# A change to a kernel

A Trainium2 kernel in Tile. Each change is traced through the code before it is run; then its result is given, and at the end why.

## The inputs

From the reference program:

~~~python
kernel_name = 'mk_adaln_ffn_d4_seqx_r4_280c99'
~~~

The reference program's inputs, by name, type and shape:

~~~text
x: float32 [32, 64, 512]
itok_B_1_198: int32 [32]
itok_B_0_7: int32 [32]
itok_B_0_6: int32 [32]
itok_Bx257_0_4111: int32 [32, 257]
itok_B_37_3939: int32 [32]
L0_cond_weights: float32 [200, 64, 64]
L0_ffn_ln1_w: float32 [512]
L0_ffn_ln2_w: float32 [512]
L0_ffn_kv_d_w: float32 [512, 128]
L0_ffn_q_d_w: float32 [512, 128]
L0_ffn_k_u_w: float32 [128, 256]
L0_ffn_v_u_w: float32 [128, 512]
L0_ffn_q_u_w: float32 [128, 256]
L0_ffn_rope_k_w: float32 [512, 256]
L0_ffn_rope_q_w: float32 [128, 256]
L0_ffn_o_w: float32 [512, 512]
L0_ffn_sh_gate: float32 [512, 256]
L0_ffn_sh_up: float32 [512, 256]
L0_ffn_sh_down: float32 [256, 512]
L0_ffn_r_gate: float32 [7, 512, 256]
L0_ffn_r_up: float32 [7, 512, 256]
L0_ffn_r_down: float32 [7, 256, 512]
L0_ffn_router_w: float32 [512, 7]
L0_ffn_router_b: float32 [7]
L1_cond_weights: float32 [8, 64, 64]
L1_ffn_gate_w: float32 [32, 512]
L1_ffn_gate_b: float32 [32]
L1_ffn_w_gate: float32 [32, 512, 256]
L1_ffn_b_gate: float32 [32, 256]
L1_ffn_w_up: float32 [32, 512, 256]
L1_ffn_b_up: float32 [32, 256]
L1_ffn_w_down: float32 [32, 256, 512]
L1_ffn_b_down: float32 [32, 512]
L2_cond_W: float32 [512, 512]
L2_cond_A: float32 [8, 16, 512]
L2_cond_Bm: float32 [8, 512, 16]
L2_cond_scalings: float32 [8]
L2_ffn_gamma: float32 [512]
L2_ffn_beta: float32 [512]
L2_ffn_mu: float32 [512, 16, 128]
L2_ffn_scale: float32 [1]
L2_ffn_W1: float32 [16, 512, 128]
L2_ffn_b1: float32 [16, 128]
L2_ffn_W2: float32 [16, 128, 512]
L2_ffn_b2: float32 [16, 512]
L3_cond_Wq: float32 [512, 512]
L3_cond_Wk: float32 [256, 512]
L3_cond_Wv: float32 [256, 512]
L3_cond_Wo: float32 [512, 512]
L3_cond_q_norm_scale: float32 [64]
L3_cond_k_norm_scale: float32 [64]
L3_cond_k_blocks: float32 [4112, 4, 16, 64]
L3_cond_v_blocks: float32 [4112, 4, 16, 64]
L3_ffn_weight: float32 [512, 512]
L3_ffn_bias: float32 [512]
~~~

## The kernel

This version passes the check below. Parts that the changes do not touch are left out, as marked.

~~~python
from contextlib import ExitStack
from functools import partial
from types import SimpleNamespace
import numpy as np
import concourse.bass as bass
import concourse.tile as tile
from concourse import mybir
F32 = mybir.dt.float32
BF16 = mybir.dt.bfloat16
F16 = mybir.dt.float16
I32 = mybir.dt.int32
U32 = mybir.dt.uint32
# ... lines 13 to 15 left out
PSUM = bass.MemoryType.PSUM
DRAM = bass.MemoryType.DRAM
P = 128
B, T, D = 32, 64, 512
NT = B * T // P
N = B * T
NEG = -1.0e30
MAGIC = 12582912.0
# ... lines 24 to 26 left out
WB = 4
# ... lines 28 to 36 left out
LEAD = 3
# ... lines 38 to 48 left out
NK = KB * BLK
CH = NK // 3
_GROUPS = ("cst", "cst01", "cst3", "cst1", "cst1s")
def _spread():
    sel, at = [], FIXED1 * 320 // P
# ... lines 54 to 119 left out
def _chunks(w):
    c = w.shape[0] // P
    return w.reshape(c, P, w.shape[1]).transpose(1, 0, 2)
def _layout(i):
    a = {}
    for k, group in _consts().items():
        a[k] = np.concatenate(list(group.values()), 1)
# ... lines 127 to 130 left out
    a["cond0"] = np.stack((c0[:, 0], c0[:, 1, ::-1]), 1).reshape(NT, 2).T
    a["cond1"] = i["itok_B_0_7"].reshape(NT, 2).T
    a["adapt"] = i["itok_B_0_6"].reshape(1, B)
    a["kvlen2"] = i["itok_B_37_3939"].reshape(NT, 2).T
    a["kvlen"] = i["itok_B_37_3939"].reshape(1, B)
    a["table"] = i["itok_Bx257_0_4111"]
    a["wc0"] = i["L0_cond_weights"].reshape(-1, 64)
    a["wc1"] = i["L1_cond_weights"].reshape(-1, 64)
    a["ln1"] = i["L0_ffn_ln1_w"].reshape(4, P).T
    a["ln2"] = i["L0_ffn_ln2_w"].reshape(4, P).T
    a["w_lat"] = np.concatenate([_chunks(i["L0_ffn_kv_d_w"]), _chunks(i["L0_ffn_q_d_w"])], 2)
# ... lines 142 to 144 left out
    a["w_kr"] = _chunks(i["L0_ffn_rope_k_w"])
    v = i["L0_ffn_v_u_w"].reshape(P, 8, 2, 32)
    a["w_v"] = v.transpose(0, 2, 1, 3).reshape(P, D)
    a["w_o"] = _chunks(i["L0_ffn_o_w"])
    a["w_sh"] = np.concatenate([_chunks(i["L0_ffn_sh_gate"]), _chunks(i["L0_ffn_sh_up"])], 2)
    a["w_shd"] = _chunks(i["L0_ffn_sh_down"])
    a["w_r0"] = _chunks(i["L0_ffn_router_w"])
    a["b_r0"] = i["L0_ffn_router_b"].reshape(1, E0)
    def experts(gate, up, down, *more):
        e = gate.shape[0]
        g = gate.reshape(e, 4, P, 256).transpose(0, 2, 1, 3).reshape(e * P, 1024)
        u = up.reshape(e, 4, P, 256).transpose(0, 2, 1, 3).reshape(e * P, 1024)
        d = down.reshape(e, 2, P, D).transpose(0, 2, 1, 3).reshape(e * P, 1024)
        more = [m.reshape(e, 2, P).transpose(0, 2, 1).reshape(e * P, 2) for m in more]
        return np.concatenate([g, u, d, *more], 1)
    a["w_e0"] = experts(i["L0_ffn_r_gate"], i["L0_ffn_r_up"], i["L0_ffn_r_down"])
    a["w_r1"] = _chunks(i["L1_ffn_gate_w"].T)
    a["b_r1"] = i["L1_ffn_gate_b"].reshape(E1, 1)
    a["w_e1"] = experts(
        i["L1_ffn_w_gate"], i["L1_ffn_w_up"], i["L1_ffn_w_down"], i["L1_ffn_b_gate"], i["L1_ffn_b_up"]
# ... lines 165 to 171 stand in the diff
    a["beta"] = i["L2_ffn_beta"].reshape(1, D)
    a["scale2"] = i["L2_ffn_scale"].reshape(1, 1)
    a["mu"] = _chunks(i["L2_ffn_mu"].reshape(D, 2048))
    a["mu_s"] = i["L2_ffn_mu"].reshape(D, 2048).T
    a["w1"] = i["L2_ffn_W1"].reshape(16, 4, P, P).transpose(2, 1, 0, 3).reshape(P, 4, 2048)
    a["b1"] = i["L2_ffn_b1"].reshape(1, 2048)
# ... lines 178 to 182 left out
    a["w_q3"] = _chunks(wq.T)
    a["w_kv3"] = _chunks(np.concatenate([i["L3_cond_Wk"], i["L3_cond_Wv"]], 0).T)
    a["w_o3"] = _chunks(i["L3_cond_Wo"].T.reshape(2, 2, 2, 64, D).transpose(0, 2, 1, 3, 4).reshape(D, D))
# ... lines 186 to 191 left out
    a["w_i8"] = _chunks(i["L3_ffn_weight"])
    a["bias3"] = i["L3_ffn_bias"].reshape(1, D)
    return {k: np.ascontiguousarray(v) for k, v in a.items()}
class Ordered:
    def __init__(self, g, engine):
        self.g, self.engine = g, engine
    def __getattr__(self, name):
        issue = getattr(self.engine, name)
        def ordered(*args, **kw):
            ins = issue(*args, **kw)
# ... lines 202 to 204 left out
class Prog:
    def __init__(self, tc, a, ctx):
        self.tc, self.nc, self.a = tc, tc.nc, a
        self.const = ctx.enter_context(tc.tile_pool(name="const", bufs=1))
        self.dram = ctx.enter_context(tc.tile_pool(name="scratch", bufs=1, space=DRAM))
# ... lines 210 to 217 left out
    def constants(self, pool, group, later=False, **kw):
        if kw:
            n = self.a[group].shape[1]
# ... lines 221 to 224 left out
        at = 0
# ... lines 226 to 228 left out
    def c(self, name):
        return self.named[name]
    def load_x(self, pool, src, i, bufs, later=False, eng=None):
# ... lines 232 to 234 left out
    def dma(self, out, in_, eng=None, later=True):
        ins = (eng or self.nc.sync).dma_start(out=out, in_=in_)
        if later:
            self.tc.keep_in_program_order(ins)
# ... lines 239 to 255 left out
    def pin(self, ins):
        self.tc.keep_in_program_order(ins)
    def first(self, at, ins):
        if at == 0:
            self.pin(ins)
    def stream(self, name):
        return self.dram.tile([N, D], F32, name=name)
# ... lines 263 to 272 left out
    def load_bcast(self, pool, name, dt=F32, parts=P, eng=None, later=False):
        n = self.a[name].shape[1]
        t = pool.tile([parts, n], dt, name=f"bc_{name}")
        self.dma(t, self.a[name][0].partition_broadcast(parts), eng, later)
        return t
# ... lines 278 to 290 left out
    def gather(self, out, src, idx, bound=None, later=False):
        kw = {} if bound is None else dict(bounds_check=bound, oob_is_err=False)
        ins = self.nc.gpsimd.indirect_dma_start(
            out=out, out_offset=None, in_=src, in_offset=bass.IndirectOffsetOnAxis(ap=idx, axis=0), **kw
        )
        if later:
            self.tc.keep_in_program_order(ins)
    def transpose4(self, ps, pool, src, name, scale=None, bufs=None, keep=None, pin=False):
        nc = self.nc
        tp = ps.tile([P, 4, P], F32, name="tp", tag="tp", **({} if bufs is None else dict(bufs=bufs)))
# ... lines 301 to 310 left out
    def power(self, pool, src, which, name, pin=False):
        out = pool.tile(list(src.shape), F32, name=name)
        ins = self.nc.gpsimd.tensor_tensor(out, src, self.c(which)[:, : src.shape[1]], ALU.pow)
# ... lines 314 to 316 left out
    def rms_scaled(self, pool, src, name, pin=False):
# ... lines 318 to 340 left out
def layer0(g, w3, pool3):
    tc, nc, a = g.tc, g.nc, g.a
    with ExitStack() as ctx:
# ... lines 344 to 348 left out
        with ExitStack() as c1:
            wp = c1.enter_context(tc.tile_pool(name="l0w", bufs=1))
# ... lines 351 to 375 left out
            bank = ps.tile([P, 512], F32, name="tok", tag="tok", bufs=1)
# ... lines 377 to 409 left out
        w3["sb"] = ctx.enter_context(tc.tile_pool(name="l3p", bufs=1))
# ... lines 411 to 414 left out
class Shared:
    def __init__(self, g):
        self.g, self.ctx = g, ExitStack()
        self.pool = self.ctx.enter_context(
            g.tc.tile_pool(name="shared", bufs=1, side="right", reuse_waits="tile")
# ... lines 420 to 422 left out
    def pieces(self, sb, ps, todo, x):
        nc, w = self.g.held, self.w
        gus, sgs, ys, acts = {}, {}, {}, {}
        def up(i, q):
# ... lines 427 to 457 left out
class Front:
    def __init__(self, g, sb, ps, w, br, ln2, at, m, x, other, xs, shared):
        self.shared = shared
        self.g, self.sb, self.ps, self.w, self.br, self.ln2 = g, sb, ps, w, br, ln2
        self.at, self.m, self.x, self.other, self.xs = at, m, x, other, xs
# ... lines 463 to 470 left out
    def turn(self, src, dst, act, scale=None):
        nc = self.g.nc
        tp = self.ps.tile([P, 4, P], F32, name="tp", tag="one")
        for c in range(4):
            self.pe.transpose(tp[:, c, :], src[:, c * P : (c + 1) * P], self.g.ident)
        if scale is not None:
            nc.vector.tensor_tensor(dst, tp, scale.unsqueeze(2).to_broadcast([P, 4, P]), ALU.mult)
        elif act:
            nc.scalar.copy(dst, tp)
        else:
            nc.vector.tensor_copy(dst, tp)
# ... lines 482 to 488 left out
        g, nc, sb = self.g, self.g.nc, self.sb
# ... lines 490 to 533 left out
        g, nc, pe, sb, w = self.g, self.g.nc, self.pe, self.sb, self.w
# ... lines 535 to 573 left out
    def scores(self, i):
        g, nc, sb = self.g, self.g.nc, self.sb
        qT, kT = self.take(i, "qT", "kT")
        s = sb.tile([P, 16, 64], F32, name="s")
        mask = g.c("causal").unsqueeze(1).to_broadcast([P, 4, 64])
        for rr in range(2):
            sp = self.ps.tile([P, 2, D], F32, name="sp", tag="big", bufs=2)
            for r2 in range(2):
                q0 = 32 * (2 * rr + r2)
                for c in range(4):
                    for b in range(2):
                        cols = slice(64 * b, 64 * b + 64)
# ... lines 586 to 629 left out
        for odd in range(2):
# ... lines 631 to 648 left out
        nc, sb = self.g.nc, self.sb
# ... lines 650 to 655 left out
    def scaled(self, i):
# ... lines 657 to 706 left out
    def up(self, i, quarters):
# ... lines 708 to 743 left out
    def tail(self):
# ... lines 745 to 775 left out
        self.scaled(c)
        self.down_rows(a)
        self.up(b, (0,))
# ... lines 779 to 781 left out
        self.up(b, (1,))
# ... lines 783 to 789 left out
        self.up(b, (2, 3))
# ... lines 791 to 793 left out
        self.up(c, (0, 1, 2))
# ... lines 795 to 797 left out
        self.up(c, (3,))
# ... lines 799 to 803 left out
def ffn(g, sb, ps, xT, wg, wu, wd, act, bias):
    nc = g.nc
    gu = ps.tile([P, 4, P], F32, name="gu", tag="mm")
    for j, wj in enumerate((wg, wu)):
        for ic in range(2):
            for c in range(4):
                nc.tensor.matmul(
                    gu[:, 2 * j + ic, :], wj[:, c, ic * P : (ic + 1) * P], xT[:, c, :], start=c == 0, stop=c == 3
# ... lines 812 to 819 left out
def l0_expert(g, sb, hT, gate, up, bias):
    nc = g.nc
    sg = sb.tile(list(gate.shape), F32, name="sg")
    nc.scalar.activation(sg, gate, AF.Sigmoid)
    nc.vector.scalar_tensor_tensor(sg, gate, 0.125, sg, ALU.mult, ALU.mult)
# ... lines 825 to 835 stand in the diff
    nc.vector.tensor_tensor(hT, up_, ga, ALU.mult)
class Moe:
    ranked = False
    def __init__(self, g, ctx, keep, E, K, caps, V, wname, wlen, act, scale, bias=None):
        self.g, self.keep, self.E, self.K, self.caps, self.V = g, keep, E, K, caps, V
        self.C = caps[0]
        self.wname, self.wlen, self.act, self.scale = wname, wlen, act, scale
        self.bias = bias
        tc = g.tc
        self.tiles = sum(caps) // P
        self.rows = g.stream(f"rows{E}")
        self.ys = g.ys[E]
        self.slot = g.const.tile([P, NT, K], I32, name=f"slot{E}")
# ... lines 849 to 855 left out
        self.stok = keep.tile([P, self.tiles], I32, name=f"stok{E}")
        self.wp = ctx.enter_context(tc.tile_pool(name=f"ew{E}", bufs=WB - 1, reuse_waits="tile"))
        self.wts, self.bds = {}, {}
# ... lines 859 to 867 left out
        ):
            at = 0
            for k, size in enumerate(sizes):
                col = 0
                while col < size:
# ... lines 873 to 876 left out
                    parts[at // P].append((k, col, row, n))
# ... lines 878 to 883 left out
    def weights(self, e, behind=False):
        if e < self.E and e not in self.wts:
            pool = self.more if e % WB == WB - 1 else self.wp
            t = pool.tile([P, self.wlen], F32, name="wt")
            if behind:
                self.g.pin(self.g.nc.vector.memset(t[0:1, 0:1], 0.0))
            self.ask_weights(t, e)
            self.wts[e] = t
# ... lines 892 to 898 stand in the diff
        self.g.dma(t, self.g.a[self.wname][e * P : (e + 1) * P, :])
    def ask_bias(self, t, e):
        self.g.dma(t, self.g.a[self.bias][e].partition_broadcast(P))
    def limit(self, sb, hot):
        return float(self.C)
    def begin(self, sb, bank, at):
        nc, iota = self.g.nc, self.g.c("iota")[:, 0 : self.E]
        self.bank, self.at = bank, at
# ... lines 907 to 909 left out
    def mark(self, sb, sl, slot, ov, i, n, tiles, bufs=1):
        nc, iota, K = self.g.nc, self.g.c("iota"), self.K
        ai = sb.tile([P, n, K], I32, name=f"ai{n}")
# ... lines 913 to 915 left out
        row = sb.tile([P, n, K], F32, name=f"row{n}")
        nc.vector.scalar_tensor_tensor(row, tl, -float(P), sl, ALU.mult, ALU.add)
# ... lines 918 to 921 left out
        for o, w, v in ((a_, tiles, tl), (b_, P, row)):
            nc.vector.tensor_tensor(
                o, iota[:, 0:w].unsqueeze(1).to_broadcast([P, n * K, w]),
                v.rearrange("p n k -> p (n k)").unsqueeze(2).to_broadcast([P, n * K, w]), ALU.is_equal,
# ... lines 926 to 938 left out
    def put(self, sb, i, n):
# ... lines 940 to 942 left out
        shape = [P, n, K, E]
        hot = sb.tile(shape, F32, name=f"hot{n}")
        nc.vector.tensor_tensor(
            hot, g.c("iota")[:, 0:E].unsqueeze(1).unsqueeze(1).to_broadcast(shape),
            fi.unsqueeze(3).to_broadcast(shape), ALU.is_equal,
# ... lines 948 to 953 left out
        at = self.at[:, 0 : n * E].rearrange("p (n e) -> p n e", n=n)
# ... lines 955 to 987 left out
    def ready(self, ctx):
        self.xp = ctx.enter_context(self.g.tc.tile_pool(name=f"ex{self.E}", bufs=8, reuse_waits="tile"))
        self.more = ctx.enter_context(self.g.tc.tile_pool(name=f"em{self.E}", bufs=1, reuse_waits="tile"))
# ... lines 991 to 1002 left out
    def beyond(self):
# ... lines 1004 to 1008 left out
        with tc.If(n > 0), ExitStack() as ctx:
# ... lines 1010 to 1024 left out
            stok = sb.tile([P, V], I32, name="vtok")
# ... lines 1026 to 1028 left out
            for i in range(NT):
                fi, place = self.chosen[:, i, :], self.place[:, i, :]
                hot = sb.tile([P, K, E], F32, name="vhot")
                nc.vector.tensor_tensor(
                    hot, iota[:, 0:E].unsqueeze(1).to_broadcast([P, K, E]),
                    fi.unsqueeze(2).to_broadcast([P, K, E]), ALU.is_equal,
# ... lines 1035 to 1043 left out
                if isinstance(cap, float):
# ... lines 1045 to 1049 left out
                ai = sb.tile([P, 1, K], I32, name="vai")
                nc.vector.tensor_copy(ai, at)
                d = sb.tile([P, K], F32, name="vd")
                nc.vector.scalar_tensor_tensor(d, a0, float(self.tiles * P), own, ALU.add, ALU.subtract)
# ... lines 1054 to 1065 left out
            eid = sb.tile([P, V], F32, name="eid")
            nc.vector.tensor_reduce(eid, past, AX.X, ALU.add)
            nc.vector.tensor_scalar(eid, eid, float(E - 1), None, ALU.min)
            if self.bias:
                each = sb.tile([P, V], I32, name="eidi")
                nc.vector.tensor_copy(each, eid)
# ... lines 1072 to 1078 stand in the diff
                xT = g.transpose4(ps, sb, xr, "vxT", self.scale)
                wg, wu, wd, bias = self.parts(wt)
                y = ffn(g, sb, ps, xT, wg, wu, wd, self.act, bias)
                yo = sb.tile([P, D], F32, name="vyo", bufs=2)
                if self.bias:
                    bd = sb.tile([P, D], F32, name="vbd", bufs=1)
                    g.gather(bd, g.a[self.bias], each[:, t : t + 1])
                    nc.vector.tensor_tensor(yo, y, bd, ALU.add)
                else:
                    g.evac(yo, y)
                r = (self.tiles + t) * P
                nc.sync.dma_start(out=self.ys[r : r + P, :], in_=yo)
    def starts(self, start):
        self.g.nc.vector.tensor_scalar(start, start, float(P), -float(self.C), ALU.mult, ALU.add)
    def parts(self, wt):
        return (
            wt[:, 0:1024].rearrange("p (c f) -> p c f", c=4), wt[:, 1024:2048].rearrange("p (c f) -> p c f", c=4),
            wt[:, 2048:3072].rearrange("p (c f) -> p c f", c=2), wt[:, 3072:] if self.wlen > 3072 else None,
        )
    def run(self, xs, per_tile):
# ... lines 1099 to 1104 left out
        with ExitStack() as ctx:
# ... lines 1106 to 1116 left out
            def turn(t):
                tp = ps.tile([P, 4, P], F32, name="tp", tag="tp")
                for c in range(4):
                    follow(nc.tensor.transpose(tp[:, c, :], xrs[t][:, c * P : (c + 1) * P], g.ident))
                for u, col, row, n in self.of_unit[t]:
                    if u not in xTs:
                        xTs[u] = sb.tile([P, 4, most], F32, name="xT", bufs=3)
                    out, src = xTs[u][:, :, col : col + n], tp[:, :, row : row + n]
                    if self.scale is None:
                        g.evac(out, src)
                    else:
                        nc.vector.tensor_tensor(
                            out, src, self.scale.unsqueeze(2).to_broadcast([P, 4, n]), ALU.mult
                        )
            def into(u, ic):
# ... lines 1132 to 1144 left out
                kw = dict(bias=None) if bias is None else dict(bias=bias[:, ic::2], bufs=2)
                self.act(g, sb, hTs[e][:, ic, at : at + n], *gu, **kw)
            def out_of(t):
# ... lines 1148 to 1155 left out
                yo = sb.tile([P, D], F32, name="yo", bufs=4)
                if self.bias:
                    for e, _, row, n in self.of_expert[t]:
                        r = slice(row, row + n)
                        nc.vector.tensor_tensor(yo[r], y[r], self.bds[e][r], ALU.add)
                else:
                    g.evac(yo, y)
                nc.sync.dma_start(out=self.ys[t * P : (t + 1) * P, :], in_=yo)
# ... lines 1164 to 1167 left out
            while turned < tiles_to(0):
                turn(turned)
# ... lines 1170 to 1172 left out
            for u in range(len(self.units)):
# ... lines 1174 to 1180 left out
                for ic in range(2):
                    for _ in into(u, ic):
                        if turned < tiles_to(u + 1):
                            turn(turned)
# ... lines 1185 to 1196 left out
                        self.weights(FIXED1)
            while done < self.tiles:
                out_of(done)
                done += 1
            if isinstance(per_tile, Side):
                per_tile.finish()
# ... lines 1203 to 1210 stand in the diff
        def fetch(pool, i, bufs):
# ... lines 1212 to 1225 stand in the diff
        return combined
class Ranked(Moe):
    ranked = True
    def begin(self, sb, ps):
        nc, g = self.g.nc, self.g
        nc.vector.memset(self.pre[:, 0], 0.0)
        self.iota = sb.tile([P, P, K1], F16, name="iota16", bufs=1)
        nc.vector.tensor_copy(self.iota, g.c("iota").unsqueeze(2).to_broadcast([P, P, K1]))
        self.table = ps.tile([TC1, P], F32, name="table", bufs=1)
        self.tok = self.keep.tile([TC1, P], F32, name="tokens1")
        self.room = self.keep.tile([P, 2, E1], F32, name="room1")
        self.widx = self.keep.tile([P, E1], I32, name="widx1")
        self.each = self.keep.tile([P, E1], I32, name="each1")
        self.fixed = self.keep.tile([P, FIXED1 * 320 // P], I32, name="fixed1")
# ... lines 1240 to 1246 left out
    def put(self, sb, ps, i, n, at):
# ... lines 1248 to 1250 left out
        new = lambda name, shape, dt, bufs: sb.tile([P, 4] + shape, dt, name=name, bufs=bufs)[:, 0:n]
# ... lines 1252 to 1254 left out
        shape = [P, n, E, K]
        nc.vector.tensor_tensor(
            hot, self.iota[:, 0:E].unsqueeze(1).to_broadcast(shape), fh.unsqueeze(2).to_broadcast(shape), ALU.is_equal
# ... lines 1258 to 1264 left out
        before = ps.tile([P, 4, E], F32, name="at", bufs=1)[:, 0:n]
# ... lines 1266 to 1270 left out
        nc.vector.tensor_tensor(
            rank.rearrange("p n k e -> p n e k"), hot, before.unsqueeze(3).to_broadcast(shape), ALU.mult
# ... lines 1273 to 1277 left out
        row = new("row", [K], F16, 2)
# ... lines 1279 to 1284 left out
        for o, w, v in ((a_, TC1, tl), (b_, P, row)):
            to = [P, n, w, K]
# ... lines 1287 to 1299 left out
    def softmax(self):
        nc, gates, vals = self.g.held, self.gates, self.vals
        shape = [P, NT, K1]
# ... lines 1303 to 1313 left out
        for o, cols, which in (
            (fixed[:, 0:2], slice(0, P), slice(0, 64, 32)), (fixed[0:64, 2:3], slice(0, 64), slice(64, 65)),
            (fixed[64:P, 2:5], slice(0, 64), slice(1, 96, 32)), (fixed[0:64, 3:5], slice(64, P), slice(1, 64, 32)),
        ):
            nc.tensor.matmul(o, tok[:, cols], ident[0:TC1, which], start=True, stop=True)
        nc.vector.tensor_copy(self.fixed, fixed)
    def rank(self, sb, ps, follow):
# ... lines 1321 to 1323 left out
        work = sb.tile([P, D], F32, name="yo", bufs=4)
# ... lines 1325 to 1327 left out
        bank = ps.tile([P, D], F32, name="y", tag="y")
        tot, nth, room = bank[:, 0:32], bank[:, 32:64], bank[:, 64:128]
        n = self.tiles - FIXED1 * 320 // P
        lists, table = bank[0:TC1, 128:256], bank[:, 256 : 256 + n]
# ... lines 1332 to 1353 left out
        for k, ((to, row, rows), j) in enumerate(todo):
# ... lines 1355 to 1365 left out
    def slots(self, sb, i, n):
        nc, K, E = self.g.nc, self.K, self.E
        shape = [P, n * K, E]
# ... lines 1369 to 1375 left out
        at = sb.tile([P, n * K], F32, name="slotf", bufs=1)
# ... lines 1377 to 1397 left out
class Bridge:
    def __init__(self, g, xs, shared):
        self.g, self.xs, self.shared, self.ctx = g, xs, shared, ExitStack()
        self.pool = self.ctx.enter_context(
            g.tc.tile_pool(name="bridge", bufs=1, side="right", reuse_waits="tile")
# ... lines 1403 to 1430 left out
class Mixed:
    def __init__(self, g, sb, ps, wp, m, before, bridge, wr, br, xs):
        self.g, self.sb, self.ps, self.wp, self.m, self.before = g, sb, ps, wp, m, before
        self.bridge, self.wr, self.br, self.xs = bridge, wr, br, xs
        self.yk, self.c, self.cT, self.parts, self.rp = {}, {}, {}, {}, {}
        self.late = []
    def fetch(self, s):
# ... lines 1438 to 1440 left out
        self.yk[s] = [self.sb.tile([P, D], F32, name="yk", bufs=K0 * (LEAD + 1)) for _ in range(K0)]
        for k, yk in enumerate(self.yk[s]):
# ... lines 1443 to 1448 left out
        for k, yk in enumerate(self.yk.pop(s)):
# ... lines 1450 to 1461 left out
    def turn(self, s):
        nc, c = self.g.held, self.c.pop(s)
        tp = self.ps.tile([P, 4, P], F32, name="tp", bufs=1)
        for cc in range(4):
            nc.tensor.transpose(tp[:, cc, :], c[:, cc * P : (cc + 1) * P], self.g.ident)
        self.cT[s] = self.sb.tile([P, 4, P], F32, name="cT", bufs=2)
        nc.scalar.copy(self.cT[s], tp)
# ... lines 1469 to 1480 left out
    def run(self):
# ... lines 1482 to 1544 left out
        for engine in ("tensor", "vector", "scalar", "vector", "scalar"):
# ... lines 1546 to 1550 left out
        assert not puts and not pieces and not self.late, puts
        m.end(self.ps)
        next(gates, None)
def layer1(g, bridge, combined, beside, w2):
    tc, nc, a = g.tc, g.nc, g.a
    with ExitStack() as ctx:
# ... lines 1557 to 1560 left out
        with ExitStack() as c1:
            wp = c1.enter_context(tc.tile_pool(name="l1w", bufs=1, reuse_waits="tile"))
            sb = c1.enter_context(tc.tile_pool(name="l1sb", bufs=3, reuse_waits="tile"))
            ps = c1.enter_context(tc.tile_pool(name="l1ps", bufs=2, space=PSUM, reuse_waits="tile"))
            wr = g.load(wp, "w_r1")
            br = wp.tile([P, 1], F32, name="br1")
            nc.vector.memset(br, 0.0)
            g.dma(br[0:E1, :], a["b_r1"])
            m.begin(sb, ps)
            Mixed(g, sb, ps, wp, m, combined.moe, bridge, wr, br, xs).run()
            bridge.close()
        for k in ("first", "pool"):
# ... lines 1573 to 1576 left out
                m.slots(sb, i - 3, 4)
            if i >= NT:
                w2["sb"], w2["ps"] = sb, ps
                next(beside, None)
        combined = m.run(xs, ahead)
        m.beyond()
# ... lines 1583 to 1602 stand in the diff
    sp = w["ps"].tile([P, 1], F32, name="sp2", tag="y")
# ... lines 1604 to 1611 stand in the diff
        if e >= 2:
            m = mus.pop(e - 2)
            nc.scalar.activation(m, m, AF.Square, accum_out=cs[:, e - 2 : e - 1])
        if e < 16:
            mus[e] = sb.tile([P, D], F32, name="mus", bufs=2)
# ... lines 1617 to 1628 stand in the diff
        pool = lambda name, bufs, **kw: ctx.enter_context(
            tc.tile_pool(name=name, bufs=bufs, reuse_waits="tile", **kw)
        )
        wp = pool("l2w", 1)
        sb = pool("l2sb", 1)
        s2 = pool("l2s2", 2)
        ps = pool("l2ps", 2, space=PSUM)
        xs, xb = g.stream("x2"), g.stream("x2b")
        x = [combined(sb, 0, 4)]
        lora = Lora(g, w, sb, s2, ps, x[0], 0)
        lora.turn()
        for k in ("gamma", "beta"):
# ... lines 1641 to 1647 stand in the diff
        norm = l2_norm_pieces(g, w, sb, s2, yp, nc.vector)
        lora = Lora(g, w, sb, s2, ps, x[1], 1)
# ... lines 1650 to 1656 stand in the diff
        for k in ("w2", "b2"):
            w[k] = g.load(wp, k, nc.scalar, True)
        w["bias3"] = g.load_bcast(wp, "bias3", eng=nc.scalar, later=True)
        xnT, nn = g.transpose4(ps, s2, xn[0], "xnT2"), xn[1]
        xn = l2_norm(g, w, sb, s2, yp)
        last = None
        rows = cache_rows(g, sb, w3)
        for i in range(NT + 1):
            soft = Softmaxes(g, w, sb, s2, ps, xnT) if i < NT else None
            mix = Mix(g, w, sb, s2, ps, x[i - 1], *last) if last else None
# ... lines 1667 to 1670 left out
            if len(x) < NT:
                t, adds = combined.fetch(sb, i + 2, 4)
                x.append(t)
            if mix and not soft:
                mix.turn(0)
                mix.turn(1)
            if soft:
                for q in range(4):
                    soft.logits(q)
                    if mix and q < 2:
                        mix.turn(q)
# ... lines 1682 to 1686 left out
            if i == 0:
                z = Mix(g, w, sb, s2, ps, None, None, None, xnT, nn, None)
            else:
                z = mix if mix.z is None else None
            early = soft and mix and not z
            lora = Lora(g, w, sb, s2, ps, x[i + 1], i + 1) if mix and i + 1 < NT else None
# ... lines 1693 to 1699 stand in the diff
                norm = l2_norm_pieces(g, w, sb, s2, lora.product())
                next(norm)
                mix.total()
                soft.over_slots()
                mix.turn(2)
            else:
# ... lines 1706 to 1723 left out
                    soft.over_slots()
                if z:
                    z.hidden(3)
                    next(rows, None)
            if mix and not early:
                if lora:
# ... lines 1730 to 1745 stand in the diff
            if mix:
                mix.dispatch(1)
                mix.combine(0)
                if lora:
                    next(norm)
                add(0)
                mix.bias()
                mix.turn(3)
# ... lines 1754 to 1761 left out
                if lora:
# ... lines 1763 to 1769 left out
            if i + 1 < NT:
                xnT, nn = g.transpose4(ps, s2, xn[0], "xnT2", pin=True), xn[1]
# ... lines 1772 to 1778 left out
def cache_rows(g, sb, w3):
    w3["rows"] = g.dram.tile([B, 3, CH, D], F32, name="oldkv")
    for b in range(B):
        for c in range(3):
            t = sb.tile([CH, D], F32, name="kvst", bufs=1)
            g.gather(t, g.a["kv"], w3["gidx"][0:CH, c * B + b : c * B + b + 1], later=True)
            g.dma(w3["rows"][b, c], t)
            yield
class Lora:
    def __init__(self, g, w, sb, s2, ps, x, i):
        self.g, self.w, self.sb, self.s2, self.ps, self.x, self.i = g, w, sb, s2, ps, x, i
    def turn(self):
        g, nc = self.g, self.g.nc
        tp = self.ps.tile([P, 4, P], F32, name="tp", tag="tp")
        for c in range(4):
# ... lines 1794 to 1821 stand in the diff
def l2_norm_pieces(g, w, sb, s2, yp, eng=None):
    nc = g.nc
    st = s2.tile([P, 6], F32, name="st")
    g.pin(nc.vector.bn_stats(st, yp))
    mv = s2.tile([P, 2], F32, name="mv")
    nc.vector.bn_aggr(mv, st)
    ve = s2.tile([P, 1], F32, name="ve")
    g.pin(nc.vector.tensor_scalar(ve, mv[:, 1:2], 1e-5, None, ALU.add))
    rs = g.power(s2, ve, "nhalf", "rs")
    yield
    xl = sb.tile([P, D], F32, name="xl")
    g.pin(nc.vector.tensor_scalar(xl, yp, mv[:, 0:1], rs, ALU.subtract, ALU.mult))
    for k, op in (("gamma", ALU.mult), ("beta", ALU.add)):
        ins = (eng or nc.gpsimd).tensor_tensor(xl, xl, w[k], op)
# ... lines 1836 to 1838 left out
    ss = s2.tile([P, 1], F32, name="ss2")
    nc.scalar.activation(sq, xl, AF.Square, accum_out=ss)
    nn = g.power(s2, ss, "half", "nn")
    yield
    g.pin(nc.vector.tensor_scalar(nn, nn, 1e-12, None, ALU.max))
    rn = s2.tile([P, 1], F32, name="rn")
    nc.vector.reciprocal(rn, nn)
    g.pin(nc.vector.tensor_scalar(xl, xl, rn, None, ALU.mult))
    yield xl, nn
class Softmaxes:
    def __init__(self, g, w, sb, s2, ps, xnT):
        self.g, self.w, self.sb, self.s2, self.ps, self.xnT = g, w, sb, s2, ps, xnT
        self.lT, self.eT = [], []
    def logits(self, q):
        g, nc, w = self.g, self.g.nc, self.w
        lp = self.ps.tile([P, 4, P], F32, name="lp2", tag="mm")
        for e in range(4):
            for c in range(4):
                g.first(e + c, nc.tensor.matmul(
                    lp[:, e, :], w["mu"][:, c, (4 * q + e) * P : (4 * q + e + 1) * P], self.xnT[:, c, :],
                    start=c == 0, stop=c == 3,
                ))
        lT = self.s2.tile([P, 4, P], F32, name="lT", bufs=8)
# ... lines 1862 to 1864 left out
        self.lT.append(lT)
# ... lines 1866 to 1893 left out
        tp = self.ps.tile([P, P], F32, name="tp2", tag="tp")
# ... lines 1895 to 1902 left out
        g.pin(nc.tensor.matmul(bp, g.ones, self.dg, start=True, stop=True))
# ... lines 1904 to 1906 left out
class Mix:
    def __init__(self, g, w, sb, s2, ps, x, eT, lT, xnT, nn, z):
        self.g, self.w, self.sb, self.s2, self.ps, self.x = g, w, sb, s2, ps, x
        self.eT, self.lT, self.xnT, self.nn, self.z = eT, lT, xnT, nn, z
        self.ews, self.hs, self.gTs, self.out = {}, {}, {}, None
    def hidden(self, q):
        g, nc, w = self.g, self.g.nc, self.w
        self.z = self.z or []
        cols = slice(q * D, (q + 1) * D)
        zp = self.ps.tile([P, D], F32, name="zp", tag="mm")
        for c in range(4):
            g.first(c, nc.tensor.matmul(zp, self.xnT[:, c, :], w["w1"][:, c, cols], start=c == 0, stop=c == 3))
# ... lines 1919 to 1921 left out
    def turn(self, q):
        g, nc = self.g, self.g.nc
        ep = self.ps.tile([P, 4, P], F32, name="ep", tag="tp")
        for e in range(4):
            g.first(e, nc.tensor.transpose(ep[:, e, :], self.eT[q][:, e, :], g.ident))
        self.ews[q] = self.s2.tile([P, 4, P], F32, name="ew")
        g.pin(nc.scalar.copy(self.ews[q], ep))
# ... lines 1929 to 1957 left out
    def combine(self, q):
        g, nc = self.g, self.g.nc
        gp = self.ps.tile([P, 4, P], F32, name="gp2", tag="gp", bufs=1)
        for e in range(4):
            for b in range(2):
                cols = slice(64 * b, 64 * b + 64)
# ... lines 1964 to 1988 left out
def layer3_ahead(g, pool, w):
# ... lines 1990 to 1997 left out
    sb = w["sb"]
    ps = w["ps"]
# ... lines 2000 to 2006 left out
    wt = g.load(sb, "w_i8", later=True)
# ... lines 2008 to 2055 left out
    row = sb.tile([P, 3 * B], F32, name="rowf")
# ... lines 2057 to 2064 left out
    wp = ps.tile([P, B * 5], F32, name="wblk", tag="tp")
# ... lines 2066 to 2078 left out
    later = []
    for at, n in ((0, P), (P, B * 5 - P)):
        tp = ps.tile([P, 2, P], F32, name="wrT", tag="tp")
# ... lines 2082 to 2089 left out
        same = sb.tile([n, B * 5], F32, name=f"same{at}")
# ... lines 2091 to 2096 left out
    lp = ps.tile([P, B * 5], F32, name="later", tag="tp")
    for k, (ok, same) in enumerate(later):
        nc.tensor.matmul(lp, ok, same, start=k == 0, stop=k == 1)
# ... lines 2100 to 2112 left out
    sc = sb.tile([P, 4], F32, name="wsc")
    nc.vector.tensor_reduce(sc, wt, AX.X, ALU.max, apply_absolute_value=True)
# ... lines 2115 to 2125 left out
        tp = ps.tile([P, 4, P], BF16, name="wtp", tag="tp")
# ... lines 2127 to 2140 left out
    sb = w["sb"]
# ... lines 2142 to 2161 left out
LATE = 5
LAST = 3
def layer3(g, w, xs, xb):
    tc, nc, a = g.tc, g.nc, g.a
    new = g.dram.tile([N, D], F32, name="newkv")
    with ExitStack() as ctx:
        pool = lambda name, bufs, **kw: ctx.enter_context(
            tc.tile_pool(name=name, bufs=bufs, reuse_waits="tile", **kw)
        )
        wp = pool("l3w", 1)
# ... lines 2172 to 2182 left out
        cols = wp.tile(list(w["oidx"].shape), I32, name="oidxs")
# ... lines 2184 to 2198 left out
        with ExitStack() as c1:
            xp = c1.enter_context(tc.tile_pool(name="l3x", bufs=4, reuse_waits="tile"))
            for part in (slice(0, 4), slice(4, NT)):
                g.dma(tab[1][:, part], w["tab"][:, 1, part])
                fetch(2 if part.start == 0 else 3)
# ... lines 2204 to 2209 left out
            xT, held, turned = {}, [], {}
            def turn(i):
                if i < NT - LAST:
                    xT[i] = g.transpose4(ps, sb, x[i], "xT3", bufs=3, keep=LAG + 3, pin=True)
                elif i < NT:
                    tp = ps.tile([P, 4, P], F32, name="tp", tag="tp", bufs=3)
                    for c in range(4):
                        g.first(c, nc.tensor.transpose(tp[:, c, :], x[i][:, c * P : (c + 1) * P], g.ident))
                    j = 4 * (i - NT + LAST)
                    xT[i] = tab[1][:, j : j + 4, :]
                    g.evac(xT[i], tp)
                fetch(i + 4)
            def heads(ps, i, q):
                tp = ps.tile([P, 4, P], F32, name="tp", tag="tp", bufs=3)
# ... lines 2224 to 2230 left out
            turn(0)
            outs = []
            for u in range(len(units) + 5):
                if u == 1:
                    g.dma(wq, a["w_q3"])
                    g.dma(tab[0], w["tab"][:, 0])
                elif u == 12:
                    w["w_o3"] = g.load(wp, "w_o3", later=True)
                    w["jt"] = g.load(wp, "jt", later=True)
                    for k in ("wqT", "wsb"):
                        t = wp.tile(list(w[k].shape), w[k].dtype, name=f"{k}3")
                        g.dma(t, w[k])
                        w[k] = t
                if u < len(units):
                    z, i = units[u]
                    if z:
                        turn(i + 1)
                    pp = ps.tile([P, D], F32, name="pp3", tag="pp", bufs=5)
                    for c in range(4):
                        nc.tensor.matmul(
# ... lines 2251 to 2257 stand in the diff
                        slow.append((i, out))
                        held.append(None)
                    elif z:
                        nc.scalar.copy(out[:, 256:512], pp[:, 256:512])
                        held.append((pp, out, l3_length(g, sb, pp[:, 0:256])))
                    else:
                        held.append((pp, out, l3_length(g, sb, pp)))
# ... lines 2265 to 2283 left out
            g.pin(nc.gpsimd.tensor_copy(cols, w["oidx"]))
            new_rows(0)
            new_rows(1)
        sb = pool("l3sb", 2)
        ps = pool("l3ps", 3, space=PSUM)
# ... lines 2289 to 2300 left out
        def project(i):
            pp = ps.tile([P, D], F32, name="pp3", tag="y3" if i % 2 else "acc", bufs=1)
            for c in range(4):
                g.first(c, nc.tensor.matmul(pp, xT[i][:, c, :], wq[:, c, :], start=c == 0, stop=c == 3))
            out = wp.tile([P, D], F32, name=f"qlate{i}")
# ... lines 2306 to 2331 left out
def l3_length(g, sb, src, late=False):
# ... lines 2333 to 2344 left out
def l3_rotate(g, sb, out, src, r, tab, alone=False):
# ... lines 2346 to 2366 left out
class Attend:
    def __init__(self, g, w, sb, ps, kvs, qT, xb):
        self.g, self.w, self.sb, self.ps, self.kvs, self.qT, self.xb = g, w, sb, ps, kvs, qT, xb
# ... lines 2370 to 2386 left out
    def mask(self, b):
# ... lines 2388 to 2390 left out
        mask = self.sb.tile([P, NK], F32, name="mask3", bufs=4)
# ... lines 2392 to 2394 left out
        nc, sb = self.g.nc, self.sb
# ... lines 2396 to 2417 left out
    def turn(self, s, j):
        nc = self.g.nc
        pp = self.ps.tile([CH, 3, P], F32, name="pT", tag="tp", bufs=3)
        for c in range(3):
            nc.tensor.transpose(pp[:, c, :], self.s[s][j][:, c * CH : (c + 1) * CH], self.g.ident)
        pT = self.sb.tile([CH, 3, P], F32, name="pTs", bufs=6)
        if j == 0:
            nc.scalar.copy(pT, pp)
        else:
            nc.vector.tensor_copy(pT, pp)
        self.pT.setdefault(s, []).append(pT)
# ... lines 2429 to 2455 left out
    def product(self, i, c):
        g, nc, sb, w = self.g, self.g.nc, self.sb, self.w
        if c == 0:
            self.yp = self.ps.tile([P, D], F32, name="y3", tag="y3", bufs=1)
            self.xt = g.load_x(sb, self.xb, i, 3)
        yp, x = self.yp, self.xt
        nc.tensor.matmul(yp, self.oT[i][:, c // 2, c % 2, :], w["w_o3"][:, c, :], start=c == 0, stop=c == 3)
        if c < 3:
            return
        sc = sb.tile([P, 1], F32, name="xsc")
        nc.vector.tensor_reduce(sc, yp, AX.X, ALU.max, apply_absolute_value=True)
        nc.vector.tensor_scalar(sc, sc, 1.0 / 127.0, 1e-12, ALU.mult, ALU.max)
        ri = sb.tile([P, 1], F32, name="xri")
        nc.vector.reciprocal(ri, sc)
        y = sb.tile([P, D], F32, name="y3s", bufs=1)
        yq = sb.tile([P, D], BF16, name="yq")
        round_int8(nc, y, yq, yp, ri)
        def turn():
            tp = self.ps.tile([P, 4, P], BF16, name="qtp", tag="tp", bufs=3)
            for c in range(4):
                nc.tensor.transpose(tp[:, c, :], yq[:, c * P : (c + 1) * P], w["idb"])
            self.yT = sb.tile([P, 4, P], BF16, name="yT")
            nc.scalar.copy(self.yT, tp)
        def finish():
            acc = self.ps.tile([P, D], F32, name="acc3", tag="acc", bufs=1)
            for c in range(4):
                nc.tensor.matmul(acc, self.yT[:, c, :], w["wqT"][:, c, :], start=c == 0, stop=c == 3)
            o = sb.tile([P, D], F32, name="out3")
            nc.vector.scalar_tensor_tensor(o, acc, sc, w["wsb"], ALU.mult, ALU.mult)
            nc.vector.tensor_tensor(o, o, x, ALU.add)
            nc.sync.dma_start(out=g.a["out"][i * P : (i + 1) * P, :], in_=o)
        self.rest += [lambda: None, turn, finish]
def program(tc, a):
    with ExitStack() as ctx:
        g = Prog(tc, a, ctx)
        w3 = {}
        pool3 = ctx.enter_context(tc.tile_pool(name="w3", bufs=1))
        bridge, combined = layer0(g, w3, pool3)
        with ExitStack() as within:
            pool = lambda name, ctx: partial(
                ctx.enter_context, tc.tile_pool(name=name, bufs=1, side="right", reuse_waits="tile")
# ... lines 2497 to 2518 left out
~~~

## The check

Each version is built for the chip and then run in the instruction-level simulator with its race detector on. The run must end, and the outputs must be finite and agree with the reference within bounds. A version can fail by a data race, a semaphore race, a deadlock, NaN or inf, wrong values, a read of memory that it has not written, or a refusal by the build. The simulator fills memory that was never written with NaN and refuses most reads of bytes that still belong to an earlier tile. Tile gives a tile its slot at its first write; tiles of one tag take their slots in the order in which the code first writes them, while other ready work may be reordered; a deadlock over slots is found when the kernel is built. The race detector takes semaphore waits and drains, with what follows from them, as order. Queue order serves between TensorE's matmuls and transposes, except in the row-tile case below; on another engine it does not order a compute instruction's write after an earlier compute instruction's read, whatever the distance. It also counts as data races, when nothing orders them, two engines on one PSUM bank and 32-partition quadrant, reads included; two matmuls from different row tiles of one tiling mode into one bank and quadrant; and two Pool instructions in which different Q7 cores both read or both write the same 16 partitions, the cores being counted from each operand's start partition. A wait on an engine's compute instruction covers its earlier compute instructions. Most reads of SBUF or PSUM bytes last written under another tensor's name are refused, padding included.

## Change 1, to the kernel above

~~~diff
--- before.py
+++ after.py
@@ -165,7 +165,7 @@
     )
     a["b_d1"] = i["L1_ffn_b_down"]
     a["w_2"] = _chunks(i["L2_cond_W"].T)
-    a["w_a"] = _chunks(i["L2_cond_A"].reshape(P, D).T)
+    a["w_a"] = i["L2_cond_A"].reshape(P, D)
     a["w_b"] = i["L2_cond_Bm"].transpose(0, 2, 1).reshape(P, D)
     a["scal"] = i["L2_cond_scalings"].reshape(8, 1)
     a["gamma"] = i["L2_ffn_gamma"].reshape(1, D)
@@ -825,11 +825,11 @@
     nc.vector.tensor_tensor(hT, up, sg, ALU.mult)
 def l1_expert(g, sb, hT, gate, up, bias, **kw):
     nc = g.nc
-    ga = sb.tile([P, gate.shape[1]], F32, name="ga")
+    ga = sb.tile([P, gate.shape[1]], F32, name="ga", bufs=2)
     nc.vector.tensor_scalar(ga, gate, bias[:, 0:1], 7.0, ALU.add, ALU.min)
     sg = sb.tile([P, gate.shape[1]], F32, name="sg", **kw)
     nc.scalar.activation(sg, ga, AF.Sigmoid, scale=1.702)
-    up_ = sb.tile([P, gate.shape[1]], F32, name="up")
+    up_ = sb.tile([P, gate.shape[1]], F32, name="up", bufs=2)
     nc.vector.tensor_scalar(up_, up, bias[:, 1:2], 7.0, ALU.add, ALU.min)
     nc.vector.tensor_scalar(up_, up_, -7.0, 1.0, ALU.max, ALU.add)
     g.pin(nc.gpsimd.tensor_tensor(ga, ga, sg, ALU.mult))
@@ -892,7 +892,7 @@
         return self.wts.get(e)
     def bias_of(self, e):
         if self.bias and e < self.E and e not in self.bds:
-            self.bds[e] = self.xp.tile([P, D], F32, name="bd", bufs=4)
+            self.bds[e] = self.xp.tile([P, D], F32, name="bd", bufs=3)
             self.ask_bias(self.bds[e], e)
         return self.bds.get(e)
     def ask_weights(self, t, e):
@@ -1072,7 +1072,7 @@
             widx = sb.tile([P, V], I32, name="widx")
             nc.vector.tensor_scalar(widx, eid, float(P), g.c("p"), ALU.mult, ALU.add)
             for t in range(V):
-                wt = sb.tile([P, self.wlen], F32, name="vwt", bufs=2)
+                wt = sb.tile([P, self.wlen], F32, name="vwt", bufs=1)
                 g.gather(wt, g.a[self.wname], widx[:, t : t + 1])
                 xr = sb.tile([P, D], F32, name="vxr", bufs=1)
                 g.gather(xr, self.rows, stok[:, t : t + 1])
@@ -1203,8 +1203,7 @@
         def combined(pool, i, bufs):
             x = g.load_x(pool, xs, i, bufs)
             for k in range(K):
-                kw = dict(name="yk", bufs=3) if k < 3 else dict(name="xl")
-                yk = pool.tile([P, D], F32, **kw)
+                yk = pool.tile([P, D], F32, name=f"z{k}")
                 g.gather(yk, self.ys, self.slot[:, i, k : k + 1], later=True)
                 g.pin(nc.vector.scalar_tensor_tensor(x, yk, self.gates[:, i, k : k + 1], x, ALU.mult, ALU.add))
             return x
@@ -1212,14 +1211,15 @@
             x = g.load_x(pool, xs, i, bufs, i < 4, nc.gpsimd if i < 4 else None)
             adds = []
             def rows(k):
-                yk = pool.tile([P, D], F32, name="yk", bufs=3)
+                kw = dict(name="z0") if i == 1 and k == 2 else dict(name="yk", bufs=2)
+                yk = pool.tile([P, D], F32, **kw)
                 g.gather(yk, self.ys, self.slot[:, i, k : k + 1], later=True)
                 adds.append(partial(add, yk, k))
             def add(yk, k):
                 g.pin(nc.vector.scalar_tensor_tensor(x, yk, self.gates[:, i, k : k + 1], x, ALU.mult, ALU.add))
                 if len(adds) < K:
                     rows(len(adds))
-            for k in range(3):
+            for k in range(3 if i == 1 else 2):
                 rows(k)
             return x, adds
         combined.fetch, combined.moe = fetch, self
@@ -1583,20 +1583,25 @@
         return combined
 def layer2_ahead(g, w):
     nc, a, first, pool = g.nc, g.a, w["first"], w["pool"]
-    names = ("w_2", "w_a", "w_b", "mu", "w1")
-    for k in names:
-        w[k] = (pool if k in ("mu", "w1") else first).tile(list(a[k].shape), F32, name=f"sb_{k}", tag=f"sb_{k}")
-    w["mask"] = pool.tile([P, B], F32, name="mask2")
+    w_2 = first.tile([P, 4, D], F32, name="sb_w_2", tag="lora0")
+    both = first.tile([P, 4, D], F32, name="sb_w_ab", tag="lora1")
+    w_a, w_b, scaled = both[:, 0], both[:, 1], [both[:, 2 + v] for v in range(2)]
+    for out, k in ((w_a, "w_a"), (w_b, "w_b"), (w_2, "w_2")):
+        g.dma(out, a[k])
+        yield
+    for k in ("mu", "w1"):
+        w[k] = pool.tile(list(a[k].shape), F32, name=f"sb_{k}", tag=f"sb_{k}")
     w["cmu"] = cmu = pool.tile([P, 16], F32, name="cmu")
-    for k in names:
-        for c in range(4 if k in ("mu", "w1") else 1):
-            part = slice(None) if k not in ("mu", "w1") else (slice(None), slice(c, c + 1))
-            g.dma(w[k][part], a[k][part])
+    w["lora"] = table = g.dram.tile([8 * P, 4 * D], F32, name="lora")
+    w["lidx"] = lidx = pool.tile([P, B], I32, name="lidx")
+    for k in ("mu", "w1"):
+        for c in range(4):
+            g.dma(w[k][:, c : c + 1], a[k][:, c : c + 1])
             yield
     sb = w["sb"]
     scale = g.load_bcast(pool, "scale2")
-    ad = g.load_bcast(pool, "adapt", I32)
-    adf = pool.tile([P, B], F32, name="adf")
+    ad = g.load_bcast(sb, "adapt", I32)
+    adf = sb.tile([P, B], F32, name="adf")
     s8 = g.load(pool, "scal")
     yield
     g.pin(nc.vector.tensor_copy(adf, ad))
@@ -1604,8 +1609,28 @@
     nc.tensor.matmul(sp, g.c("sel8")[0:8, :], s8, start=True, stop=True)
     sc = pool.tile([P, 1], F32, name="sc2")
     nc.vector.tensor_copy(sc, sp)
-    nc.vector.tensor_scalar(w["mask"], adf, g.c("pd16"), sc, ALU.is_equal, ALU.mult)
+    nc.vector.tensor_scalar(lidx, adf, float(P), g.c("p"), ALU.mult, ALU.add)
+    odd = pool.tile([P, 2], F32, name="odd2")
+    nc.vector.tensor_scalar(odd[:, 0:1], g.c("pd16"), 0.5, 0.25, ALU.mult, ALU.subtract)
+    nc.vector.tensor_scalar(odd[:, 0:1], odd[:, 0:1], MAGIC, MAGIC, ALU.add, ALU.subtract)
+    nc.vector.scalar_tensor_tensor(odd[:, 1:2], odd[:, 0:1], -2.0, g.c("pd16"), ALU.mult, ALU.add)
+    nc.vector.tensor_scalar(odd[:, 0:1], odd[:, 1:2], -1.0, 1.0, ALU.mult, ALU.add)
+    for v in range(2):
+        nc.vector.tensor_scalar(scaled[v], w_a, odd[:, v : v + 1], sc, ALU.mult, ALU.mult)
     yield
+    to = table.rearrange("(j v p) (c d) -> v p j c d", j=4, v=2, c=4)
+    def folded(c, n):
+        cols = slice(n * P, (n + 1) * P)
+        for v in range(2):
+            bank = w["ps"].tile([P, 4, P], F32, name="fold", tag=("y", "tp")[v])
+            for j in range(4):
+                r = slice(32 * j, 32 * j + 32)
+                g.first(v + j, nc.tensor.matmul(
+                    bank[:, j, :], scaled[v][r, c * P : (c + 1) * P], w_b[r, cols], start=True, stop=True
+                ))
+            o = sb.tile([P, 4, P], F32, name="folds", tag="mus", bufs=2)
+            nc.vector.tensor_tensor(o, bank, w_2[:, c, cols].unsqueeze(1).to_broadcast([P, 4, P]), ALU.add)
+            g.dma(to[v][:, :, c, cols], o)
     cs = pool.tile([P, 16], F32, name="cs2")
     mus = {}
     for e in range(18):
@@ -1617,12 +1642,21 @@
             g.dma(mus[e], a["mu_s"][e * P : (e + 1) * P, :])
         yield
         if e < 16:
+            folded(e // 4, e % 4)
             yield
+    w["folded"] = folded_rows(g, w, 0)
     cn = g.power(pool, cs, "half", "cn")
     yield
     nc.vector.tensor_scalar(cn, cn, 1e-12, None, ALU.max)
     nc.vector.reciprocal(cmu, cn)
     nc.vector.tensor_scalar(cmu, cmu, scale, None, ALU.mult)
+def folded_rows(g, w, i):
+    out = []
+    for h in range(2):
+        t = w["first"].tile([P, 4, D], F32, name=f"w_l{h}", tag=f"lora{h}")
+        g.gather(t.rearrange("p c d -> p (c d)"), w["lora"], w["lidx"][:, 2 * i + h : 2 * i + h + 1], later=True)
+        out.append(t)
+    return out
 def layer2(g, w, combined, first, w3):
     tc, nc, a = g.tc, g.nc, g.a
     with ExitStack() as ctx:
@@ -1641,7 +1675,6 @@
             w[k] = g.load_bcast(wp, k, eng=nc.scalar, later=True)
         t, adds = combined.fetch(sb, 1, 4)
         x.append(t)
-        lora.adapter()
         yp = lora.product()
         for k in range(K1):
             adds[k]()
@@ -1650,7 +1683,6 @@
         lora.turn()
         next(norm)
         next(norm)
-        lora.adapter()
         xn = next(norm)
         yp = lora.product()
         w["b1"] = g.load_bcast(wp, "b1", eng=nc.scalar, later=True)
@@ -1693,7 +1725,6 @@
             if early:
                 lora.turn()
                 mix.sums()
-                lora.adapter()
                 soft.highest()
                 soft.divide(3)
                 mix.dispatch(0)
@@ -1730,16 +1761,15 @@
                     lora.turn()
                 mix.sums()
                 mix.dispatch(0)
-                if lora:
-                    lora.adapter()
                 mix.turn(2)
                 if lora:
                     norm = l2_norm_pieces(g, w, sb, s2, lora.product())
                     next(norm)
                     if i + 2 == NT:
-                        w3["w_kv3"] = first.tile([P, 4, D], F32, name="w_kv3", tag="sb_w_2")
+                        w3["w_kv3"] = first.tile([P, 4, D], F32, name="w_kv3", tag="lora0")
                         g.dma(w3["w_kv3"], a["w_kv3"])
-                        w3["x3"] = [first.tile([P, D], F32, name="x3", tag=f"sb_{k}") for k in ("w_a", "w_b")]
+                        x3 = first.tile([P, 4, D], F32, name="x3", tag="lora1")
+                        w3["x3"], w3["late"] = ([x3[:, j] for j in (k, k + 1)] for k in (0, 2))
                         for j in range(2):
                             g.dma(w3["x3"][j], xs[j * P : (j + 1) * P, :])
                 mix.total()
@@ -1794,28 +1824,18 @@
             g.first(c, nc.tensor.transpose(tp[:, c, :], self.x[:, c * P : (c + 1) * P], g.ident))
         self.xT = self.sb.tile([P, 4, P], F32, name="fT")
         nc.scalar.copy(self.xT, tp)
-    def adapter(self):
+    def product(self):
         g, nc, w, i = self.g, self.g.nc, self.w, self.i
-        ap = self.ps.tile([P, 2, T], F32, name="ap2", tag="tp")
-        for c in range(4):
-            g.first(c, nc.tensor.matmul(
-                ap.rearrange("p b t -> p (b t)"), w["w_a"][:, c, :], self.xT[:, c, :], start=c == 0, stop=c == 3
-            ))
-        self.am = self.s2.tile([P, 2, T], F32, name="am")
-        g.pin(nc.vector.tensor_tensor(
-            self.am, ap, w["mask"][:, 2 * i : 2 * i + 2].unsqueeze(2).to_broadcast([P, 2, T]), ALU.mult
-        ))
-    def product(self):
-        g, nc, w = self.g, self.g.nc, self.w
         yp = self.ps.tile([P, D], F32, name="yp", tag="mm")
         for c in range(4):
-            g.first(c, nc.tensor.matmul(yp, self.xT[:, c, :], w["w_2"][:, c, :], start=c == 0, stop=False))
-        nc.tensor.matmul(yp, self.am.rearrange("p b t -> p (b t)"), w["w_b"], start=False, stop=True)
+            for h in range(2):
+                r = slice(64 * h, 64 * h + 64)
+                g.first(c + h, nc.tensor.matmul(
+                    yp[r, :], self.xT[:, c, r], w["folded"][h][:, c, :], start=c == 0, stop=c == 3
+                ))
+        if i + 1 < NT:
+            w["folded"] = folded_rows(g, w, i + 1)
         return yp
-    def run(self):
-        self.turn()
-        self.adapter()
-        return self.product()
 def l2_norm(g, w, sb, s2, yp):
     *_, out = l2_norm_pieces(g, w, sb, s2, yp)
     return out
@@ -2251,7 +2271,7 @@
                             pp, xT[i][:, c, :], (w["w_kv3"] if z else wq)[:, c, :], start=c == 0, stop=c == 3
                         )
                     late = not z and i >= NT - LATE
-                    out = wp.tile([P, D], F32, name=f"qlate{i}") if late else sb.tile([P, D], F32, name="qkv3", bufs=6)
+                    out = w["late"][i - NT + LATE] if late else sb.tile([P, D], F32, name="qkv3", bufs=6)
                     outs.append(out)
                     if late:
                         nc.scalar.copy(out, pp)
~~~

### Trace

1. The hunks, in order.
- `_layout`: `a["w_a"]` becomes `[P, D]` untransposed; partition = adapter*16 + rank, free = input feature.
- `l1_expert`: tags `ga`, `up` get `bufs=2`.
- `bias_of`: tag `bd` 4 to 3 slots.
- `beyond`: tag `vwt` 2 to 1 slot.
- `combined`: one tile per k, tags `z0`..`z{K-1}`.
- `fetch`: tag `yk` 3 to 2 slots; `z0` for i == 1, k == 2; two gathers ahead, three for i == 1.
- `layer2_ahead`, head: tags `lora0` (`w_2`) and `lora1` (`w_a`, `w_b`, two `scaled` views) in `first`, each `[P, 4, D]`; DRAM `table` `[1024, 2048]`; `lidx`; `ad`, `adf` move to `sb`.
- `layer2_ahead`, middle: `lidx`, `odd`, `scaled`; new `folded`, with PSUM tile `fold` `[P, 4, P]` on tags `y`/`tp` and SBUF `folds` on tag `mus`.
- `layer2_ahead`, tail: `folded(e // 4, e % 4)` per e; `folded_rows` gathers into `lora0`/`lora1`.
- `layer2`: three `lora.adapter()` calls removed; `w_kv3`, `x3`, `late` move to the `lora` tags.
- `Lora`: `adapter`, `run` removed; `product` writes `yp` in two partition halves.
- `layer3`: late outputs go to `w["late"]`.

2. Is `odd` right? From the old line `tensor_scalar(w["mask"], adf, g.c("pd16"), sc, ALU.is_equal, ALU.mult)`, `pd16` is compared with the adapter number, so it is p // 16, 0 to 7; its definition is left out. The new value is pd16*0.5 − 0.25, rounded through `MAGIC`: 0 gives −0.25 to 0, 1 gives 0.25 to 0, 2 gives 0.75 to 1, 3 gives 1.25 to 1, 7 gives 3.25 to 3. `odd[:, 1:2]` = pd16 − 2*that = parity, and `odd[:, 0:1]` = 1 − parity. No value sits on a half. `scaled[v]` keeps the partitions of adapters with parity v, times `sc`. Both pointer scalars are F32, a shared dtype as required.

3. Does the table index agree? `to = table.rearrange("(j v p) (c d) -> v p j c d", j=4, v=2, c=4)`: row = j*256 + v*128 + p = (2j + v)*128 + p. Partitions 32j..32j+31 hold adapters 2j and 2j+1, and `scaled[v]` zeroes the other one. So `bank[:, j, :]` = A(2j+v)^T B(2j+v) for input chunk c, columns n. `lidx = adf*128 + p` selects that row; adapter 7, p = 127 gives 1023, the last row. `w_2[:, c, cols]` is added with a broadcast over j. All 16 (c, n) pairs times two v cover 1024 x 2048 before `folded_rows(g, w, 0)`. The arithmetic matches the removed path.

4. Which PE tiles do the `folded` matmuls use? `r = slice(32 * j, 32 * j + 32)`; `matmul(bank[:, j, :], scaled[v][r, c * P : (c + 1) * P], w_b[r, cols], start=True, stop=True)`. Contraction is 32 partitions, both operands starting at 0, 32, 64, 96 for j = 0..3. The Trainium skill, "TensorE: Matmul & The Clock Gate", states that the row tile comes from the operands' start partition, at 0/32/64/96, and that such matmuls run concurrently. All four starts are legal, and the four instructions are four different row tiles of one tiling mode (32 rows by 128 columns).

5. Where do they write? `bank = w["ps"].tile([P, 4, P], F32, name="fold", ...)` is 4*128*4 = 2048 bytes per partition, one bank. j = 0 writes bytes 0..511, j = 1 512..1023, j = 2 1024..1535, j = 3 1536..2047, each on all 128 partitions, so all four quadrants. The four row tiles share bank and quadrant. The Trainium skill, "PSUM — Partial Sum Buffer", states that different row tiles may not access one bank at once, that software must synchronise them, and that disjoint columns give no protection. `start=True` on each does no harm to values, since nothing accumulates.

6. Is there order between j = 0 and j = 1? The four matmuls are back to back on TensorE with no other engine's instruction between them in dataflow. They read `scaled[v]` and `w_b`, both ready before j = 0, so every input wait is met at the first. `g.first(v + j, ...)` calls `pin` only when `at == 0`, that is v = 0, j = 0, and `pin` is `keep_in_program_order`, an issue order and not a semaphore wait or drain. Tile gives two TensorE writes into one tile queue order only, and the check refuses queue order across row tiles. First trip: e = 0, c = 0, n = 0, v = 0, row tile 0 then row tile 32 into the `y` bank, unordered. The same recurs for v = 1 on `tp`, at e = 7 (c = 1, n = 3) and at e = 15 (c = 3, n = 3): 32 banks, three adjacent pairs each. The conflict holds on every schedule.

7. Can the build stop earlier on tag `mus`? Two slots, 2048 bytes each for both `mus` and `folds`. Order of first writes: `mus[0]`, folds v0, v1 (e = 0), `mus[1]`, folds, folds, then at e = 2 the `Square` on `mus[0]` precedes `mus[2]`. `mus[0]` holds slot A until its activation, which needs only its own DMA and `cs`; it waits on no fold. Folds v0 takes slot B and frees it after its DMA out; v1 follows. The activation is ready work that may be moved ahead, unless the left-out lines pin it. Even unmoved, ScalarE has no fold instruction in front of it, the DMAs being on `nc.sync`. No cycle appears.

8. Tags `lora0`/`lora1`. `folded_rows(g, w, 0)` needs `w_2` and `both` released; their last readers are the e = 15 matmuls and adds, which the gather depends on through `table` anyway. In `product`, the gather for i+1 follows the matmuls of i in code. The last gather is for tile 15, columns 30 and 31 of `lidx`, inside B = 32. `w_kv3` and `x3` take the tags at `i + 2 == NT`, after `lora.product()` for tile 15, which gathers nothing more.

9. `product`: `yp[r, :]` with 128-row contraction and 64 columns; h = 0 writes quadrants 0-1, h = 1 quadrants 2-3. These are column tiles of the same row tile, and each `start=c == 0` clears only its own quadrants, so the two groups accumulate independently.

10. Slot cuts. `fetch` with `yk` at 2: in the code `add(0)` reads the first tile before `rows(2)` (`rows(3)` for i == 1) writes the third. `vwt` at 1: each trip's readers precede the next gather in code. `ga`, `up` at 2: each is consumed within its call. `bd` at 3 depends on how far ahead `bias_of` is called, which is left out.

11. `w["late"]` holds two views, `x3[:, 2]` and `x3[:, 3]`, indexed `i - NT + LATE` with `LATE = 5`. An i of 13 or more with `not z` would index past the list; the contents of `units` are left out, and `project` with `LAST = 3` makes its own `qlate` tiles, which fits units ending at 12. `lora1` grows to 8 KiB per partition; the totals cannot be formed.

12. Weighing. The row-tile conflict of steps 4 to 6 rests on printed lines, is certain on every schedule and is met at the first `folded` call, during layer 1. A build refusal over space, the partition-96 operand or `bd` slots would come earlier but is only possible. The forecast is a PSUM bank conflict reported as a data race.

Verdict before the run: it fails with a data race (chance of passing: 6 in 100).

### Result

The version failed with a data race.

~~~text
PsumBankConflict: PSUM bank conflict (core 0): PE WRITE(fold_9969) and the earlier PE WRITE(fold_9969) both use PSUM bank 3, partitions 0-31, and nothing orders them: the earlier instruction is PE instruction #3585 and engine PE is only synchronized with PE instructions through #3578. PSUM collision: two Tensor Engine matmuls from different row tiles (stationary operands at SBUF partitions 0 and 32, tiling mode 32x128) write the same PSUM bank quadrant (partitions 0-127 and 0-127) without ordering. The PE array runs different row tiles of one tiling mode concurrently; on trn2 this is NRT error 1004 (PSUM_COLLISION) at 4 or more fp32 columns per matmul and silently wrong sums at 1-2 columns.
Prior Instruction I-9970 :  PE Matmult wait:S[DVE_49]>=1760 out=[dt.float32@fold_9969_set:[[512, 128], [1, 128]]] in=[dt.float32@sb_w_ab_9382_set+512:[[2048, 32], [1, 128]], dt.float32@sb_w_ab_9382_set+1024:[[2048, 32], [1, 128]]] start_tensor_calc=True stop_tensor_calc=True tile_size=(32, 128) tile_position=(0, 0) 
Current Instruction I-9971 :  PE Matmult out=[dt.float32@fold_9969_set+128:[[512, 128], [1, 128]]] in=[dt.float32@sb_w_ab_9382_set+66048:[[2048, 32], [1, 128]], dt.float32@sb_w_ab_9382_set+66560:[[2048, 32], [1, 128]]] start_tensor_calc=True stop_tensor_calc=True tile_size=(32, 128) tile_position=(32, 0) 
~~~

## Trying a fix

Steps 4 to 6 found it: #3585 is the row-32 matmul into `fold_9969`, bank 3, synchronized only through #3578, unordered after row 0. A repair must give each bank one row tile; one matmul over all 512 columns of `w_b` does, without another bank.

~~~diff
--- before.py
+++ after.py
@@ -1620,16 +1620,14 @@
     yield
     to = table.rearrange("(j v p) (c d) -> v p j c d", j=4, v=2, c=4)
-    def folded(c, n):
-        cols = slice(n * P, (n + 1) * P)
+    def folded(c, j):
+        r = slice(32 * j, 32 * j + 32)
         for v in range(2):
-            bank = w["ps"].tile([P, 4, P], F32, name="fold", tag=("y", "tp")[v])
-            for j in range(4):
-                r = slice(32 * j, 32 * j + 32)
-                g.first(v + j, nc.tensor.matmul(
-                    bank[:, j, :], scaled[v][r, c * P : (c + 1) * P], w_b[r, cols], start=True, stop=True
-                ))
-            o = sb.tile([P, 4, P], F32, name="folds", tag="mus", bufs=2)
-            nc.vector.tensor_tensor(o, bank, w_2[:, c, cols].unsqueeze(1).to_broadcast([P, 4, P]), ALU.add)
-            g.dma(to[v][:, :, c, cols], o)
+            bank = w["ps"].tile([P, D], F32, name="fold", tag=("y", "tp")[v])
+            g.first(v, nc.tensor.matmul(
+                bank, scaled[v][r, c * P : (c + 1) * P], w_b[r, :], start=True, stop=True
+            ))
+            o = sb.tile([P, D], F32, name="folds", tag="mus", bufs=2)
+            nc.vector.tensor_tensor(o, bank, w_2[:, c, :], ALU.add)
+            g.dma(to[v][:, j, c, :], o)
     cs = pool.tile([P, 16], F32, name="cs2")
     mus = {}
~~~

Each `fold` tile now receives one matmul from one row tile, and its slot is reused only after the vector add has read it. The 16 calls times two v still fill 4 chunks of 8 adapters, with the same tile sizes and pinned instructions. No space is added. The risk is a later fault the first one hid: the `late` views, a slot cut or the half-partition `yp` matmuls, none of which this run reached. Chance of passing: 77 in 100.

The patched version passed the check.

The run confirms that the conflict is gone and nothing else fails; the slot cuts, `late` views and `yp` halves passed only together, and the patched version was not run on a chip. The patch cures the fault and gives up only four row tiles overlapping in one bank. "#3585 is the row-32 matmul" is false: it is the earlier, row-0 one. "A repair must" is too strong: waits between row tiles would also serve. "None of which this run reached" is too broad: the message comes from the simulator, so the build had already accepted the slot cuts and the indexing of `w["late"]`, and only their run could still fail.

## Why change 1 failed

The deciding rule is in the message and in the Trainium skill, "PSUM — Partial Sum Buffer": different row tiles may not write one bank and quadrant together, so software must synchronise them. Before the change, the removed `adapter` and the old `product` contracted over all 128 partitions, one row tile, where queue order serves.

A chip would be harmed: 128 fp32 columns per matmul is above the 4 at which error 1004 is raised (not run).

The trace in hindsight. Steps 4 to 6 decided it, and the message names the pair foreseen. Step 1 miscounts: the diff removes four `lora.adapter()` calls from `layer2`, not three, which does not touch the verdict.

The runs settle step 12's doubts: the build accepted the space, the partition-96 operand, `bd` at 3 slots and the `mus` slots of step 7. No second fault was named. The patched version keeps `odd`, `lidx`, `product`, the slot cuts and `w["late"]`, which bears out steps 2 and 8 to 11 in the simulator only, and not one by one.

Left-out lines underlay step 2 (`pd16`), step 6 (the pool `w["ps"]`), step 7 (pinning of the `Square`), step 10 (`bias_of` lead) and step 11 (`units`).

To carry over. When a change slices matmul operands to part of the 128 partitions at different starts, check that no two row tiles of one tiling mode write one PSUM bank and 32-partition quadrant unless a wait or a drain orders them; disjoint columns of one bank and TensorE queue order do not separate such row tiles.
